# GpSimd scatter loops: repeated constant waits replaced by a small Pool instruction ahead of each batch of indirect DMAs

A Trainium2 kernel in raw Bass, reviewed for correctness before it was run.

## The reference

~~~python
import numpy as np
import jax
import jax.numpy as jnp
def _softmax(x, axis=-1):
    return jax.nn.softmax(x, axis=axis)
def _gelu(x):
    return jax.nn.gelu(x, approximate=True)
def _silu(x):
    return jax.nn.silu(x)
def _sigmoid(x):
    return jax.nn.sigmoid(x)
def _layernorm(x, axis=-1, eps=1e-05):
    m = jnp.mean(x, axis=axis, keepdims=True)
    v = jnp.var(x, axis=axis, keepdims=True)
    return (x - m) / jnp.sqrt(v + eps)
def _scatter_add(tgt, idx, src, axis=0):
    return tgt.at[idx].add(src)
def _segment_sum(src, seg, n):
    return jax.ops.segment_sum(src, seg, n)
kernel_name = 'mk_audio_tower_d2_tok_audfeat512_r4_273de5'
def setup_inputs(seed: int=0):
    np.random.seed(seed)
    _w = jnp.asarray
    def _rec_inputs():
        import jax
        import jax.numpy as jnp
        _rk = jax.random.key(seed)
        x = -0.000605797 + 1.00053 * jax.random.normal(jax.random.fold_in(_rk, 1), (32, 250, 64), jnp.float32)
        return x
    x = _rec_inputs()
    def _L0_tok_setup():
        import jax, jax.numpy as jnp
        import numpy as np
        PATCH_SIZES = [4, 8, 16]
        B, S, D, H = (32, 250, 64, 128)
        key = jax.random.key(seed)
        ks = jax.random.split(key, 8)
        inp = {'x': jax.random.normal(ks[0], (B, S, D), dtype=jnp.float32)}
        for i, p in enumerate(PATCH_SIZES):
            fan_in = p * D
            inp[f'W{i}'] = jax.random.normal(ks[1 + 2 * i], (H, fan_in), dtype=jnp.float32) / np.sqrt(fan_in).astype(np.float32)
            inp[f'b{i}'] = jax.random.normal(ks[2 + 2 * i], (H,), dtype=jnp.float32) * 0.01
        inp['pos'] = jax.random.normal(ks[7], (1, 250, H), dtype=jnp.float32)
        return inp
    _L0_tok_all = _L0_tok_setup()
    _L0_tok_in = {k: v for k, v in _L0_tok_all.items() if k in ('W0', 'b0', 'W1', 'b1', 'W2', 'b2', 'pos')}
    del _L0_tok_all
    def _L0_attn_setup():
        import jax, jax.numpy as jnp
        import numpy as np
        DT = 0.01
        DAMP_MIN = 0.0005
        key = jax.random.key(seed)
        ks = jax.random.split(key, 6)
        B_batch, L, Din, N = (4, 1024, 128, 64)
        u = jax.random.normal(ks[0], (B_batch, L, Din), dtype=jnp.float32)
        A_real = jax.random.normal(ks[1], (N,), dtype=jnp.float32) * 0.1 - DAMP_MIN
        A_imag = jax.random.normal(ks[2], (N,), dtype=jnp.float32)
        B_mat = jax.random.normal(ks[3], (N, Din), dtype=jnp.float32) * 0.02
        C_mat = jax.random.normal(ks[4], (Din, N), dtype=jnp.float32) * 0.02
        D_vec = jax.random.normal(ks[5], (Din,), dtype=jnp.float32)
        return {'u': u, 'A_real': A_real, 'A_imag': A_imag, 'B_mat': B_mat, 'C_mat': C_mat, 'D_vec': D_vec}
    _L0_attn_all = _L0_attn_setup()
    _L0_attn_in = {k: v for k, v in _L0_attn_all.items() if k in ('A_real', 'A_imag', 'B_mat', 'C_mat', 'D_vec')}
    del _L0_attn_all
    def _L0_ffn_setup():
        import jax, jax.numpy as jnp
        import numpy as np
        B, S, D, E, O = (256, 64, 128, 16, 128)
        key = jax.random.key(seed)
        k_x, k_wg, k_bg, k_we, k_be = jax.random.split(key, 5)
        scale_g = 1.0 / np.sqrt(D)
        scale_e = 1.0 / np.sqrt(D)
        return {'x': jax.random.normal(k_x, (B, S, D), dtype=jnp.float32), 'Wg': jax.random.uniform(k_wg, (D, E), jnp.float32, -scale_g, scale_g), 'bg': jax.random.uniform(k_bg, (E,), jnp.float32, -scale_g, scale_g), 'We': jax.random.uniform(k_we, (E, D, O), jnp.float32, -scale_e, scale_e), 'be': jax.random.uniform(k_be, (E, O), jnp.float32, -scale_e, scale_e)}
    _L0_ffn_all = _L0_ffn_setup()
    _L0_ffn_in = {k: v for k, v in _L0_ffn_all.items() if k in ('Wg', 'bg', 'We', 'be')}
    del _L0_ffn_all
    def _L1_attn_setup():
        import jax, jax.numpy as jnp
        import numpy as np
        B, S, D = (8, 1024, 128)
        EPS = 1e-06
        def _forward(x_seq, Wq, bq, Wk, bk, Wv, bv, Wa, ba):
            q = jax.nn.relu(jnp.einsum('bsd,ed->bse', x_seq, Wq) + bq)
            k = jax.nn.relu(jnp.einsum('bsd,ed->bse', x_seq, Wk) + bk)
            v = jnp.einsum('bsd,ed->bse', x_seq, Wv) + bv
            a = jax.nn.sigmoid(jnp.einsum('bsd,ed->bse', x_seq, Wa) + ba)
            qs, ks_, vs, as_ = (jnp.swapaxes(t, 0, 1) for t in (q, k, v, a))
            def step(carry, inp):
                s, z = carry
                q_t, k_t, v_t, a_t = inp
                s = a_t[:, :, None] * s + k_t[:, :, None] * v_t[:, None, :]
                z = a_t * z + k_t
                num = jnp.einsum('bi,bij->bj', q_t, s)
                den = jnp.sum(q_t * z, axis=-1, keepdims=True) + EPS
                return ((s, z), num / den)
            s0 = jnp.zeros((x_seq.shape[0], x_seq.shape[2], x_seq.shape[2]), x_seq.dtype)
            z0 = jnp.zeros((x_seq.shape[0], x_seq.shape[2]), x_seq.dtype)
            _, ys = jax.lax.scan(step, (s0, z0), (qs, ks_, vs, as_))
            return jnp.swapaxes(ys, 0, 1)
        key = jax.random.key(seed)
        ks = jax.random.split(key, 9)
        scale = 1.0 / np.sqrt(D)
        inp = {'x_seq': jax.random.normal(ks[0], (B, S, D), dtype=jnp.float32), 'Wq': jax.random.uniform(ks[1], (D, D), jnp.float32, -scale, scale), 'bq': jax.random.uniform(ks[2], (D,), jnp.float32, -scale, scale), 'Wk': jax.random.uniform(ks[3], (D, D), jnp.float32, -scale, scale), 'bk': jax.random.uniform(ks[4], (D,), jnp.float32, -scale, scale), 'Wv': jax.random.uniform(ks[5], (D, D), jnp.float32, -scale, scale), 'bv': jax.random.uniform(ks[6], (D,), jnp.float32, -scale, scale), 'Wa': jax.random.uniform(ks[7], (D, D), jnp.float32, -scale, scale), 'ba': jax.random.uniform(ks[8], (D,), jnp.float32, -scale, scale)}
        return inp
    _L1_attn_all = _L1_attn_setup()
    _L1_attn_in = {k: v for k, v in _L1_attn_all.items() if k in ('Wq', 'bq', 'Wk', 'bk', 'Wv', 'bv', 'Wa', 'ba')}
    del _L1_attn_all
    def _L1_ffn_setup():
        import jax, jax.numpy as jnp
        import numpy as np
        CAPACITY_FACTOR = 1.2
        key = jax.random.key(seed)
        k1, k2, k3 = jax.random.split(key, 3)
        B, S, D, E = (8, 1024, 128, 16)
        x = jax.random.normal(k1, (B, S, D), dtype=jnp.float32)
        switch_w = jax.random.normal(k2, (E, D), dtype=jnp.float32) * 0.02
        switch_b = jnp.zeros((E,), dtype=jnp.float32)
        expert_w = jax.random.normal(k3, (E, D, D), dtype=jnp.float32) * 0.02
        expert_b = jnp.zeros((E, D), dtype=jnp.float32)
        return {'x': x, 'switch_w': switch_w, 'switch_b': switch_b, 'expert_w': expert_w, 'expert_b': expert_b}
    _L1_ffn_all = _L1_ffn_setup()
    _L1_ffn_in = {k: v for k, v in _L1_ffn_all.items() if k in ('switch_w', 'switch_b', 'expert_w', 'expert_b')}
    del _L1_ffn_all
    return {'x': x, 'L0_tok_W0': _L0_tok_in['W0'], 'L0_tok_b0': _L0_tok_in['b0'], 'L0_tok_W1': _L0_tok_in['W1'], 'L0_tok_b1': _L0_tok_in['b1'], 'L0_tok_W2': _L0_tok_in['W2'], 'L0_tok_b2': _L0_tok_in['b2'], 'L0_tok_pos': _L0_tok_in['pos'], 'L0_attn_A_real': _L0_attn_in['A_real'], 'L0_attn_A_imag': _L0_attn_in['A_imag'], 'L0_attn_B_mat': _L0_attn_in['B_mat'], 'L0_attn_C_mat': _L0_attn_in['C_mat'], 'L0_attn_D_vec': _L0_attn_in['D_vec'], 'L0_ffn_Wg': _L0_ffn_in['Wg'], 'L0_ffn_bg': _L0_ffn_in['bg'], 'L0_ffn_We': _L0_ffn_in['We'], 'L0_ffn_be': _L0_ffn_in['be'], 'L1_attn_Wq': _L1_attn_in['Wq'], 'L1_attn_bq': _L1_attn_in['bq'], 'L1_attn_Wk': _L1_attn_in['Wk'], 'L1_attn_bk': _L1_attn_in['bk'], 'L1_attn_Wv': _L1_attn_in['Wv'], 'L1_attn_bv': _L1_attn_in['bv'], 'L1_attn_Wa': _L1_attn_in['Wa'], 'L1_attn_ba': _L1_attn_in['ba'], 'L1_ffn_switch_w': _L1_ffn_in['switch_w'], 'L1_ffn_switch_b': _L1_ffn_in['switch_b'], 'L1_ffn_expert_w': _L1_ffn_in['expert_w'], 'L1_ffn_expert_b': _L1_ffn_in['expert_b']}
def reference(x, L0_tok_W0, L0_tok_b0, L0_tok_W1, L0_tok_b1, L0_tok_W2, L0_tok_b2, L0_tok_pos, L0_attn_A_real, L0_attn_A_imag, L0_attn_B_mat, L0_attn_C_mat, L0_attn_D_vec, L0_ffn_Wg, L0_ffn_bg, L0_ffn_We, L0_ffn_be, L1_attn_Wq, L1_attn_bq, L1_attn_Wk, L1_attn_bk, L1_attn_Wv, L1_attn_bv, L1_attn_Wa, L1_attn_ba, L1_ffn_switch_w, L1_ffn_switch_b, L1_ffn_expert_w, L1_ffn_expert_b):
    import jax
    import jax.numpy as jnp
    def _L0_tok_ref(x, W0, b0, W1, b1, W2, b2, pos):
        import jax, jax.numpy as jnp
        import numpy as np
        PATCH_SIZES = [4, 8, 16]
        B, S, D, H = (32, 250, 64, 128)
        Ws = [W0, W1, W2]
        bs = [b0, b1, b2]
        batch, seq_len, d = x.shape
        min_len = seq_len - max(PATCH_SIZES) + 1
        embs = []
        for p, W, b in zip(PATCH_SIZES, Ws, bs):
            idx = jnp.arange(min_len)[:, None] + jnp.arange(p)[None, :]
            win = x[:, idx, :]
            Wk = W.reshape(-1, p, d)
            embs.append(jnp.einsum('blpd,hpd->blh', win, Wk) + b)
        out = jnp.stack(embs, axis=1).mean(axis=1)
        return out + pos[:, :min_len, :]
    def _L0_attn_ref(u, A_real, A_imag, B_mat, C_mat, D_vec):
        import jax, jax.numpy as jnp
        import numpy as np
        DT = 0.01
        DAMP_MIN = 0.0005
        L = u.shape[1]
        a_real = -jnp.abs(A_real) - DAMP_MIN
        A = jax.lax.complex(a_real, A_imag)
        denom = 1.0 - DT * 0.5 * A
        A_bar = (1.0 + DT * 0.5 * A) / denom
        B_bar = DT * B_mat.astype(jnp.complex64) / denom[:, None]
        k = jnp.arange(L, dtype=jnp.float32)
        A_pow = A_bar[:, None] ** k[None, :]
        v = jnp.einsum('bld,nd->bln', u.astype(jnp.complex64), B_bar)
        n_fft = 2 * L
        v_f = jnp.fft.fft(v, n=n_fft, axis=1)
        k_f = jnp.fft.fft(A_pow.T, n=n_fft, axis=0)
        y = jnp.fft.ifft(v_f * k_f[None, :, :], axis=1)[:, :L, :]
        y_out = jnp.einsum('bln,dn->bld', y, C_mat.astype(jnp.complex64)).real
        return y_out + u * D_vec
    def _L0_ffn_ref(x, Wg, bg, We, be):
        import jax, jax.numpy as jnp
        import numpy as np
        B, S, D, E, O = (256, 64, 128, 16, 128)
        scores = jax.nn.softmax(jnp.mean(x, axis=1) @ Wg + bg, axis=-1)
        idx = jnp.argmax(scores, axis=-1)
        gate = jnp.take_along_axis(scores, idx[:, None], axis=-1)
        W_sel = We[idx]
        b_sel = be[idx]
        y = jnp.einsum('bsd,bdo->bso', x, W_sel) + b_sel[:, None, :]
        return gate[:, :, None] * y
    def _L1_attn_ref(x_seq, Wq, bq, Wk, bk, Wv, bv, Wa, ba):
        import jax, jax.numpy as jnp
        import numpy as np
        B, S, D = (8, 1024, 128)
        EPS = 1e-06
        def _forward(x_seq, Wq, bq, Wk, bk, Wv, bv, Wa, ba):
            q = jax.nn.relu(jnp.einsum('bsd,ed->bse', x_seq, Wq) + bq)
            k = jax.nn.relu(jnp.einsum('bsd,ed->bse', x_seq, Wk) + bk)
            v = jnp.einsum('bsd,ed->bse', x_seq, Wv) + bv
            a = jax.nn.sigmoid(jnp.einsum('bsd,ed->bse', x_seq, Wa) + ba)
            qs, ks_, vs, as_ = (jnp.swapaxes(t, 0, 1) for t in (q, k, v, a))
            def step(carry, inp):
                s, z = carry
                q_t, k_t, v_t, a_t = inp
                s = a_t[:, :, None] * s + k_t[:, :, None] * v_t[:, None, :]
                z = a_t * z + k_t
                num = jnp.einsum('bi,bij->bj', q_t, s)
                den = jnp.sum(q_t * z, axis=-1, keepdims=True) + EPS
                return ((s, z), num / den)
            s0 = jnp.zeros((x_seq.shape[0], x_seq.shape[2], x_seq.shape[2]), x_seq.dtype)
            z0 = jnp.zeros((x_seq.shape[0], x_seq.shape[2]), x_seq.dtype)
            _, ys = jax.lax.scan(step, (s0, z0), (qs, ks_, vs, as_))
            return jnp.swapaxes(ys, 0, 1)
        return _forward(x_seq, Wq, bq, Wk, bk, Wv, bv, Wa, ba)
    def _L1_ffn_ref(x, switch_w, switch_b, expert_w, expert_b):
        import jax, jax.numpy as jnp
        import numpy as np
        CAPACITY_FACTOR = 1.2
        B, S, D = x.shape
        E = switch_w.shape[0]
        N = B * S
        xf = x.reshape(N, D)
        logits = xf @ switch_w.T + switch_b
        probs = jax.nn.softmax(logits, axis=-1)
        route_probs = jnp.max(probs, axis=-1)
        routes = jnp.argmax(probs, axis=-1)
        oh = jax.nn.one_hot(routes, E, dtype=jnp.int32)
        pos = jnp.take_along_axis(jnp.cumsum(oh, axis=0), routes[:, None], axis=1)[:, 0] - 1
        capacity = int(CAPACITY_FACTOR * N / E)
        keep = pos < capacity
        buf = jnp.zeros((E, capacity, D), dtype=xf.dtype).at[routes, pos].set(xf)
        y = jnp.einsum('ecd,efd->ecf', buf, expert_w) + expert_b[:, None, :]
        gathered = y[routes, jnp.minimum(pos, capacity - 1)]
        out = jnp.where(keep[:, None], gathered, xf) * route_probs[:, None]
        return out.reshape(B, S, D)
    h = _L0_tok_ref(x, L0_tok_W0, L0_tok_b0, L0_tok_W1, L0_tok_b1, L0_tok_W2, L0_tok_b2, L0_tok_pos)
    h = h + _L0_attn_ref(_layernorm(h, axis=-1), L0_attn_A_real, L0_attn_A_imag, L0_attn_B_mat, L0_attn_C_mat, L0_attn_D_vec)
    h = h + _L0_ffn_ref(_layernorm(h, axis=-1), L0_ffn_Wg, L0_ffn_bg, L0_ffn_We, L0_ffn_be)
    h = h + _L1_attn_ref(_layernorm(h, axis=-1), L1_attn_Wq, L1_attn_bq, L1_attn_Wk, L1_attn_bk, L1_attn_Wv, L1_attn_bv, L1_attn_Wa, L1_attn_ba)
    h = h + _L1_ffn_ref(_layernorm(h, axis=-1), L1_ffn_switch_w, L1_ffn_switch_b, L1_ffn_expert_w, L1_ffn_expert_b)
    return h
_drawn_inputs = setup_inputs
def setup_inputs(seed=0):
    import zlib
    import numpy as np
    out = dict(_drawn_inputs(seed))
    spreads = {'L1_ffn_switch_b': (0.0, 0.304), 'L1_ffn_expert_b': (0.0, 0.8)}
    factors = {'L0_tok_b0': 8.0,
     'L0_tok_b1': 5.995,
     'L0_tok_b2': 7.855,
     'L0_attn_A_real': 8.0,
     'L0_attn_A_imag': 8.0,
     'L0_attn_B_mat': 8.0,
     'L0_attn_C_mat': 8.0,
     'L0_ffn_be': 23.005,
     'L1_attn_bq': 8.0,
     'L1_attn_bk': 8.0,
     'L1_attn_Wa': 6.32,
     'L1_attn_ba': 47.579,
     'L1_ffn_expert_w': 4.84}
    for name, (base, spread) in spreads.items():
        noise = np.random.default_rng([zlib.crc32(name.encode()), seed]).standard_normal(out[name].shape)
        drawn = base * np.exp(spread * noise) if base else spread * noise
        out[name] = jnp.asarray(drawn.astype(out[name].dtype))
    for name, factor in factors.items():
        out[name] = (out[name] * factor).astype(out[name].dtype)
    return out
~~~

## The kernel before

This version passed the check below.

Parts that the change does not touch are left out, as marked.

~~~python
from contextlib import ExitStack
import concourse.bass as bass
from concourse import mybir
ALU = mybir.AluOpType
ACT = mybir.ActivationFunctionType
AX_X = mybir.AxisListType.X
F32 = mybir.dt.float32
BF16 = mybir.dt.bfloat16
I32 = mybir.dt.int32
P = 128
B = 32
S_IN = 250
D_IN = 64
PATCH = 16
L = S_IN - PATCH + 1
BU = 2
W = BU * L
U = B // BU
NTOK = B * L
TAPS = PATCH // 2
XT = S_IN - 1
N_STATE = 64
E = 16
LN_EPS = 1e-5
ATTN_EPS = 1e-6
TILE = 128
TPB = 2
LP = TPB * TILE
NT = BU * TPB
RT = 94
RM = W // RT
CAP = int(1.2 * NTOK / E)
ET = 113
EM = -(-CAP // ET)
REGION = ET * EM
ROW = 2 * P + 2
NOWHERE = 1.0e6
DT = 0.01
DAMP_MIN = 0.0005
LN_EXP = "natural_log_exp_and_others"
WB_IN = 16 * 9
PADS = 2 * 4 + 2
R_STEPS = 15
LEVELS = [1, 2, 4, 8, 16]
CONSTS = [("ident", P), ("center", P), ("mean", P), ("ones", P), ("upper", P), ("diag32", 32)] + \
    [(f"level{s}", 32) for s in LEVELS] + [("first_wins", E), ("slot_base", E), ("expert_id", E), ("token", RM)]
C_OFF = {}
C_W = 0
for _n, _w in CONSTS:
    C_OFF[_n] = (C_W, C_W + _w)
    C_W += _w
def kernel_body(nc, ins, slots, out):
    ctx = ExitStack()
    with ctx:
        def sb(name, shape, dt=F32):
            return ctx.enter_context(nc.sbuf_tensor(name, shape, dt))
        def pb(name, n=1):
            return ctx.enter_context(nc.psum_tensor(name, [P, n, 512], F32))
        def sem(name):
            return ctx.enter_context(nc.semaphore(name))
        cst = sb("cst", [P, C_W])
        def const(name):
            a, b = C_OFF[name]
            return cst[:, a:b]
        h = sb("h", [P, NTOK])
        u2 = sb("u2", [P, NTOK])
        xin = [sb(f"xin{i}", [P, BU, XT]) for i in range(2)]
        wconv = sb("wconv", [P, TAPS, P])
        wconv1 = sb("wconv1", [P, TAPS // 2, P])
        wconv0 = sb("wconv0", [P, TAPS // 4, P])
        posb = sb("posb", [P, L])
        cols = sb("cols", [P, 16])
        ssm_in = sb("ssm_in", [P, P])
        ssm_out = sb("ssm_out", [P, P])
        tab = sb("tab", [P, 24])
        cosn = sb("cosn", [P, 256])
        sinn = sb("sinn", [P, 256])
        tmpn = sb("tmpn", [P, 256])
        tin = sb("tin", [P, L])
        tout = sb("tout", [P, L])
        decay = sb("decay", [P, BU, L])
        sq = sb("sq", [P, W])
        std = sb("std", [P, W])
        rstd = sb("rstd", [P, W])
        sq2 = sb("sq2", [P, W])
        std2 = sb("std2", [P, W])
        rstd2 = sb("rstd2", [P, W])
        u1 = sb("u1", [P, W])
        vin = sb("vin", [P, W])
        state = sb("state", [P, W])
        msum = sb("msum", [P, B])
        eps = sb("eps", [P, 1])
        wg = sb("wg", [P, E])
        gate_b = sb("gate_b", [B, E])
        be0 = sb("be0", [E, P])
        gs = sb("gs", [B, 8 * E])
        gT = sb("gT", [E, B])
        pick_f = sb("pick_f", [B, 1])
        pick = sb("pick", [1, B], I32)
        gate = sb("gate", [P, B])
        gbias = sb("gbias", [P, B])
        wsel = [sb(f"wsel{i}", [P, BU, P]) for i in range(2)]
        ffn = sb("ffn", [P, W])
        wqkav = sb("wqkav", [P, 4, P])
        bv = sb("bv", [P, P])
        u3 = sb("u3", [P, BU, LP])
        q = [sb(f"q{i}", [P, BU, LP]) for i in range(2)]
        k = [sb(f"k{i}", [P, BU, LP]) for i in range(2)]
        a = [sb(f"a{i}", [P, BU, LP]) for i in range(2)]
        v = [sb(f"v{i}", [P, NT, P + 1]) for i in range(2)]
        qs = sb("qs", [P, BU * LP])
        prod = {n: sb(f"prod{n}", [P, BU * LP // n]) for n in (2, 4, 8, 16, 32, 64)}
        near = sb("near", [P, NT, 32])
        attn = sb("attn", [P, BU, 3, P])
        den = sb("den", [P, BU, TPB])
        rden = sb("rden", [P, BU, TPB])
        mixed = sb("mixed", [P, NT, P])
        h3 = [sb(f"h3_{i}", [P, W]) for i in range(2)]
        u4 = sb("u4", [P, W])
        wswitch = sb("wswitch", [P, E])
        bswitch = sb("bswitch", [RT, E])
        upper_bf = sb("upper_bf", [RT, RT], BF16)
        ones_bf = sb("ones_bf", [RT, RT], BF16)
        r1 = {n: sb(f"r_{n}", [RT, RM, E]) for n in "logit shifted exps first cand rank ranked based".split()}
        onehot = sb("onehot", [RT, RM, E], BF16)
        r0 = {n: sb(f"r0_{n}", [RT, RM]) for n in "top best total prob rank base over slotf tok".split()}
        slot = [sb(f"slot{i}", [RT, RM], I32) for i in range(2)]
        seen = sb("seen", [RT, E])
        pay = [sb(f"pay{i}", [RT, RM, ROW]) for i in range(2)]
        plain = [sb(f"plain{i}", [RT, RM, P]) for i in range(2)]
        empty = sb("empty", [ET, EM, ROW])
        wexp = sb("wexp", [P, E, P])
        bexp = sb("bexp", [ET, E, P])
        rows = [sb(f"rows{i}", [ET, EM, ROW]) for i in range(2)]
        ut = sb("ut", [P, EM, ET])
        res = [sb(f"res{i}", [ET, EM, P]) for i in range(2)]
        where = [sb(f"where{i}", [ET, EM], I32) for i in range(2)]
        pair = [pb(f"pair{i}", 2) for i in range(4)]
        psH, psC, psV, psB, psY, psC2, psV2, psM = [p[:, i, :] for p in pair for i in range(2)]
        bk = [p[:, i, :] for p in pair for i in range(2)]
        near_ps, far_ps, route_ps = pair[1], pair[2], pair[3]
        names = """cst_in weights_in ssm_in_dma conv_w x0 x1 conv_done h0 cen1 sq1 var1 std1 rstd1 u1_ready bu vin_ready
            scan_done state_ready y1 dterm h1 cen2 sq2_ready var2 std2_ready rstd2_ready u2_ready msum_ready
            dve_setup tables eps_ready
            wb_in empty_ready prefilled route_bf pads_ready gate_pe gate_dve gate_act pick_ready
            wsel0 wsel1 ffn_y ffn_done h2 cen3 sq3 var3 ln3 rstd3 u3_ready q_mm k_mm a_mm v_mm q_ready k_ready a_ready v_ready
            qs_ready lv1 lv2 lv4 lv8 lv16 lv32 lv64 lv128 upd masked near_placed far_placed cross_placed
            av den_ready rden_ready mixed_ready mixed_T h3
            cen4 sq4 var4 ln4 rstd4 u4_ready r_dve ranks_read r_shifted exps_ready onehot_ready prob_ready
            u4T hT pay_u pay_h slot_ready plain_ready plain_out0 plain_out1 sent0 sent1
            rows0 rows1 rowsT ut_ready expert_y res_mm res_ready where_ready done0 done1""".split()
        s = {n: sem(n) for n in names}
        def units(eng, body, depth):
            peel = depth + depth % 2
            for u in range(peel):
                body(u, u % 2)
            with eng.Fori(peel // 2, U // 2) as k:
                body(2 * k, 0)
                body(2 * k + 1, 1)
            for u in range(U, U + depth):
                body(u, u % 2)
        def live(u, k=0):
            return not isinstance(u, int) or 0 <= u - k < U
        def need(eng, name, value):
            if not isinstance(value, int) or value > 0:
                eng.wait_ge(s[name], value)
        def dma_slot(eng, name, u, par):
            each = 16 * (RM if name == "sent" else 1)
            eng.wait_ge(s[f"{name}{par}"], u // 2 * each if isinstance(u, int) else (u - par) * (each // 2))
        def seg(t, u):
            return t[:, bass.ds(u * W, W)]
        def two(ap):
            return ap.rearrange("p (b t) -> p b t", b=BU)
        def near_at(n):
            bank, c = (0, n * P) if n < 2 else ((n + 1) % 2, 0)
            return near_ps[:, bank, c:c + P]
        block = ctx.enter_context(nc.Block())
        @block.sync
        def _(sp):
            sp.dma_start(wconv[:, :, :], ins["wconv2"]).then_inc(s["weights_in"], 16)
            sp.dma_start(wconv1[:, :, :], ins["wconv1"]).then_inc(s["weights_in"], 16)
            sp.dma_start(wconv0[:, :, :], ins["wconv0"]).then_inc(s["weights_in"], 16)
            sp.dma_start(cols[:, :], ins["cols"]).then_inc(s["weights_in"], 16)
            sp.dma_start(posb[:, :], ins["pos"]).then_inc(s["weights_in"], 16)
            def load_x(k, par):
                u = 2 * k + par
                need(sp, "conv_done", u - 1)
                sp.dma_start(xin[par][:, :, :], ins["x2"][:, bass.ds(u * BU, BU), :]).then_inc(s[f"x{par}"], 16)
            load_x(0, 0)
            sp.dma_start(cst[:, :], ins["cst"]).then_inc(s["cst_in"], 16)
            load_x(0, 1)
            for dst, name in ((wg, "wg"), (gate_b, "bg"), (be0, "be"), (bv, "bv"), (wswitch, "wswitch"),
                              (bswitch, "bswitch")):
                sp.dma_start(dst[:, :], ins[name]).then_inc(s["wb_in"], 16)
            sp.dma_start(wqkav[:, :, :], ins["wqkav"]).then_inc(s["wb_in"], 16)
            sp.dma_start(wexp[:, :, :], ins["wexp"]).then_inc(s["wb_in"], 16)
            sp.dma_start(bexp[:, :, :], ins["bexp"]).then_inc(s["wb_in"], 16)
            sp.dma_start(ssm_in[:, :], ins["ssm_in"]).then_inc(s["ssm_in_dma"], 16)
            sp.dma_start(ssm_out[:, :], ins["ssm_out"]).then_inc(s["ssm_in_dma"], 16)
            with sp.Fori(1, U // 2) as k:
                load_x(k, 0)
                load_x(k, 1)
            def load_expert(k, par):
                u = 2 * k + par
                need(sp, "ffn_y", u - 1)
                for b in range(BU):
                    e = sp.value_load(pick[0:1, bass.ds(u * BU + b, 1)], min_val=0, max_val=E - 1)
                    sp.dma_start(wsel[par][:, b, :], ins["we"][bass.ds(e, 1), :, :].rearrange("e d o -> (e d) o"))\
                      .then_inc(s[f"wsel{par}"], 16)
            def store_plain(k, par):
                u = 2 * k + par
                need(sp, "plain_ready", u + 1)
                sp.dma_start(out[bass.ds(u * W, W), :].rearrange("(m p) f -> p m f", p=RT), plain[par][:, :, :])\
                  .then_inc(s[f"plain_out{par}"], 16)
            sp.wait_ge(s["pick_ready"], 1)
            load_expert(0, 0)
            load_expert(0, 1)
            with sp.Fori(1, U // 2) as t:
                load_expert(t, 0)
                store_plain(t - 1, 0)
                load_expert(t, 1)
                store_plain(t - 1, 1)
            store_plain(U // 2 - 1, 0)
            store_plain(U // 2 - 1, 1)
            for par in range(2):
                sp.wait_ge(s[f"sent{par}"], 16 * RM * U // 2)
                sp.wait_ge(s[f"plain_out{par}"], 16 * U // 2)
            def load_rows(t, par):
                e = 2 * t + par
                need(sp, "res_ready", e - 1)
                need(sp, "where_ready", e - 1)
                sp.dma_start(rows[par][:, :, :], slots[bass.ds(e * REGION, REGION), :].rearrange("(p m) c -> p m c", m=EM))\
                  .then_inc(s[f"rows{par}"], 16)
            load_rows(0, 0)
            load_rows(0, 1)
            with sp.Fori(1, E // 2) as t:
                load_rows(t, 0)
                load_rows(t, 1)
        @block.gpsimd
        def _(pool):
            pool.memset(empty[:, :, :], 0.0).then_inc(s["empty_ready"], 1)
            pool.wait_ge(s["empty_ready"], 1)
            pool.memset(empty[:, :, ROW - 1:ROW], NOWHERE).then_inc(s["empty_ready"], 1)
            for t in q + k:
                pool.memset(t[:, :, L:LP], 0.0).then_inc(s["pads_ready"], 1)
            for t in a:
                pool.memset(t[:, :, L:LP], 1.0).then_inc(s["pads_ready"], 1)
            for t in v:
                pool.memset(t[:, :, P:P + 1], 1.0).then_inc(s["pads_ready"], 1)
            pool.memset(u3[:, :, L:LP], 0.0).then_inc(s["pads_ready"], 1)
            pool.memset(attn[:, :, :, :], 0.0).then_inc(s["pads_ready"], 1)
            pool.wait_ge(s["pads_ready"], PADS)
            def body(u, par):
                y = u - 2
                if live(y):
                    pool.wait_ge(s["prefilled"], 16 * E)
                    need(pool, "slot_ready", y + 1)
                    need(pool, "plain_ready", y + 1)
                    for m in range(RM):
                        pool.indirect_dma_start(
                            out=slots, out_offset=bass.IndirectOffsetOnAxis(ap=slot[par][:, m:m + 1], axis=0),
                            in_=pay[par][:, m, :], in_offset=None, bounds_check=E * REGION - 1, oob_is_err=False)\
                            .then_inc(s[f"sent{par}"], 16)
            pool.wait_ge(s["prefilled"], 16 * E)
            units(pool, body, 2)
            def scatter(t, par):
                e = 2 * t + par
                pool.wait_ge(s["plain_out0"], 16 * U // 2)
                need(pool, "res_ready", e + 1)
                need(pool, "where_ready", e + 1)
                for m in range(EM):
                    pool.indirect_dma_start(
                        out=out, out_offset=bass.IndirectOffsetOnAxis(ap=where[par][:, m:m + 1], axis=0),
                        in_=res[par][:, m, :], in_offset=None, bounds_check=NTOK - 1, oob_is_err=False)\
                        .then_inc(s[f"done{par}"], 16)
            for par in range(2):
                pool.wait_ge(s[f"plain_out{par}"], 16 * U // 2)
            with pool.Fori(0, E // 2) as t:
                scatter(t, 0)
                scatter(t, 1)
            for par in range(2):
                pool.wait_ge(s[f"done{par}"], 16 * EM * E // 2)
        @block.tensor
        def _(pe):
            pe.wait_ge(s["conv_w"], 1)
            def x_wait(u, par):
                if isinstance(u, int):
                    pe.wait_ge(s[f"x{par}"], 16 * (u // 2 + 1))
                else:
                    pe.wait_ge(s[f"x{par}"], (u - par) * 8 + 16)
            def conv(u, par, a, b):
                for j in range(a, b):
                    mm = pe.matmul(psH[:, 0:W], wconv[:, j, :], xin[par][:, :, 2 * j:2 * j + L],
                                   start=(j == 0), stop=(j == TAPS - 1))
                if b == TAPS:
                    mm.then_inc(s["conv_done"], 1)
            def body(u, par):
                v, y = u - 1, u - 2
                if live(y):
                    need(pe, "state_ready", y + 1)
                    need(pe, "h1", y)
                    pe.matmul(psY[:, 0:W], ssm_out[:, :], state[:, :], start=True, stop=True).then_inc(s["y1"], 1)
                if live(u):
                    x_wait(u, par)
                    need(pe, "h0", u)
                    conv(u, par, 0, 2)
                if live(v):
                    need(pe, "h0", v + 1)
                    need(pe, "u1_ready", v)
                    pe.matmul(psC[:, 0:W], const("center"), seg(h, v), start=True, stop=True).then_inc(s["cen1"], 1)
                if live(y):
                    need(pe, "h1", y + 1)
                    need(pe, "u2_ready", y)
                    pe.matmul(psC2[:, 0:W], const("center"), seg(h, y), start=True, stop=True).then_inc(s["cen2"], 1)
                if live(u):
                    conv(u, par, 2, 4)
                if live(v):
                    need(pe, "sq1", v + 1)
                    need(pe, "std1", v)
                    pe.matmul(psV[:, 0:W], const("mean"), sq[:, :], start=True, stop=True).then_inc(s["var1"], 1)
                if live(y):
                    need(pe, "sq2_ready", y + 1)
                    need(pe, "std2_ready", y)
                    pe.matmul(psV2[:, 0:W], const("mean"), sq2[:, :], start=True, stop=True).then_inc(s["var2"], 1)
                if live(u):
                    conv(u, par, 4, 6)
                if live(v):
                    need(pe, "u1_ready", v + 1)
                    need(pe, "vin_ready", v)
                    pe.matmul(psB[:, 0:W], ssm_in[:, :], u1[:, :], start=True, stop=True).then_inc(s["bu"], 1)
                if live(u):
                    conv(u, par, 6, 8)
            pe.wait_ge(s["cst_in"], 16)
            pe.wait_ge(s["ssm_in_dma"], 32)
            units(pe, body, 2)
            gps = bk[0]
            pe.wait_ge(s["wb_in"], WB_IN)
            pe.wait_ge(s["msum_ready"], U)
            pe.wait_ge(s["h0"], U)
            pe.wait_ge(s["vin_ready"], U)
            pe.wait_ge(s["h1"], U)
            pe.matmul(gps[0:B, 0:E], msum[:, :], wg[:, :], start=True, stop=True).then_inc(s["gate_pe"], 1)
            pe.wait_ge(s["gate_dve"], 2)
            pe.matmul(bk[1][0:E, 0:B], gs[:, 3 * E:4 * E], const("ident")[0:B, 0:B], start=True, stop=True)
            pe.matmul(bk[2][0:1, 0:B], pick_f[:, :], const("ident")[0:B, 0:B], start=True, stop=True)\
              .then_inc(s["gate_pe"], 1)
            pe.wait_ge(s["gate_dve"], 3)
            pe.matmul(bk[3][:, 0:B], const("ones")[0:E, :], gT[:, :], start=True, stop=True)
            pe.matmul(bk[4][:, 0:B], be0[:, :], gT[:, :], start=True, stop=True).then_inc(s["gate_pe"], 1)
            pe.wait_ge(s["gate_dve"], 4)
            pe.wait_ge(s["pads_ready"], PADS)
            pe.wait_ge(s["route_bf"], 2)
            def near_level(n, kk, qq):
                for m in range(NT):
                    for g in range(4):
                        at = m * TILE + 32 * g
                        mm = pe.matmul(near_at(n)[32 * g:32 * g + 32, m * 32:m * 32 + 32],
                                       kk[:, at:at + 32], qq[:, at:at + 32], start=True, stop=True)
                return mm
            def far_level(kk, size):
                for m in range(NT):
                    for at in range(0, TILE, 2 * size):
                        c = m * TILE + at
                        mm = pe.matmul(far_ps[at:at + size, 0, c + size:c + 2 * size], kk[:, c:c + size],
                                       qs[:, c + size:c + 2 * size], start=True, stop=True)
                return mm
            def body(u, par):
                v_, y = u - 1, u - 2
                vp = 1 - par
                kf = k[vp][:, :, :].rearrange("p b t -> p (b t)")
                qf = q[vp][:, :, :].rearrange("p b t -> p (b t)")
                if live(v_):
                    need(pe, "qs_ready", v_ + 1)
                    need(pe, "k_ready", v_ + 1)
                    need(pe, "q_ready", v_ + 1)
                    need(pe, "mixed_ready", v_)
                    near_level(0, kf, qf)
                    near_level(1, kf, qs).then_inc(s["lv1"], 1)
                if live(u):
                    if isinstance(u, int):
                        pe.wait_ge(s[f"wsel{par}"], 32 * (u // 2 + 1))
                    else:
                        pe.wait_ge(s[f"wsel{par}"], (u - par) * 16 + 32)
                    need(pe, "a_ready", u)
                    for b in range(BU):
                        mm = pe.matmul(bk[0][:, b * L:(b + 1) * L], wsel[par][:, b, :],
                                       u2[:, bass.ds(u * W + b * L, L)], start=True, stop=True)
                    mm.then_inc(s["ffn_y"], 1)
                for n, size in enumerate((2, 4, 8, 16)):
                    if live(v_):
                        need(pe, "upd", v_ * 7 + n + 1)
                        if n > 0:
                            need(pe, "masked", v_ * 6 + n + 1)
                        near_level(n + 2, kf, qs).then_inc(s[f"lv{size}"], 1)
                    if size == 2 and live(y):
                        need(pe, "h3", y + 1)
                        need(pe, "plain_ready", y)
                        pe.matmul(bk[6][:, 0:W], const("center"), h3[par][:, :], start=True, stop=True).then_inc(s["cen4"], 1)
                    if size == 4 and live(u):
                        need(pe, "h2", u + 1)
                        need(pe, "v_ready", u)
                        pe.matmul(bk[1][:, 0:W], const("center"), seg(h, u), start=True, stop=True).then_inc(s["cen3"], 1)
                    if size == 8 and live(y):
                        need(pe, "sq4", y + 1)
                        pe.matmul(bk[7][:, 0:W], const("mean"), sq2[:, :], start=True, stop=True).then_inc(s["var4"], 1)
                    if size == 16 and live(u):
                        need(pe, "sq3", u + 1)
                        need(pe, "ffn_done", u + 1)
                        pe.matmul(bk[0][:, 0:W], const("mean"), sq[:, :], start=True, stop=True).then_inc(s["var3"], 1)
                if live(v_):
                    need(pe, "upd", v_ * 7 + 5)
                    need(pe, "h3", v_)
                    far_level(kf, 32).then_inc(s["lv32"], 1)
                if live(y):
                    need(pe, "u4_ready", y + 1)
                    need(pe, "ln4", y + 1)
                    for m in range(RM):
                        mm = pe.matmul(bk[7][0:RT, m * E:(m + 1) * E], u4[:, m * RT:(m + 1) * RT], wswitch[:, :],
                                       start=True, stop=True)
                    for m in range(RM):
                        dst = bk[6][0:RT, m * P:(m + 1) * P] if m < 4 else bk[7][0:RT, 384:512]
                        mm = pe.transpose(dst, u4[:, m * RT:(m + 1) * RT], const("ident"))
                    mm.then_inc(s["u4T"], 1)
                if live(v_):
                    need(pe, "upd", v_ * 7 + 6)
                    far_level(kf, 64).then_inc(s["lv64"], 1)
                if live(u):
                    need(pe, "u3_ready", u + 1)
                    need(pe, "ln3", u + 1)
                    pe.matmul(two(bk[0][:, 0:W]), wqkav[:, 0, :], u3[:, :, 0:L], start=True, stop=True).then_inc(s["q_mm"], 1)
                    pe.matmul(two(bk[1][:, 0:W]), wqkav[:, 1, :], u3[:, :, 0:L], start=True, stop=True).then_inc(s["k_mm"], 1)
                if live(v_):
                    need(pe, "upd", v_ * 7 + 7)
                    for b in range(BU):
                        mm = pe.matmul(far_ps[:, 1, b * P:(b + 1) * P], kf[:, b * LP:b * LP + TILE],
                                       qs[:, b * LP + TILE:(b + 1) * LP], start=True, stop=True)
                    mm.then_inc(s["lv128"], 1)
                if live(u):
                    need(pe, "q_ready", u + 1)
                    pe.matmul(two(bk[0][:, 0:W]), wqkav[:, 2, :], u3[:, :, 0:L], start=True, stop=True).then_inc(s["a_mm"], 1)
                    need(pe, "k_ready", u + 1)
                    for m in range(NT):
                        mm = pe.matmul(bk[1][:, m * P:(m + 1) * P], u3[:, m // TPB, (m % TPB) * TILE:(m % TPB + 1) * TILE],
                                       wqkav[:, 3, :], start=True, stop=True)
                    mm.then_inc(s["v_mm"], 1)
                if live(y):
                    need(pe, "onehot_ready", y + 1)
                    need(pe, "pay_u", y * RM + RM)
                    oh = onehot[:, :, :].rearrange("p m e -> p (m e)")
                    pe.matmul(bk[7][0:RT, 96:96 + RM * E], upper_bf[:, :], oh[:, 0:RM * E], start=True, stop=False,
                              skip_group_check=True)
                    for d in range(1, RM + 1):
                        mm = pe.matmul(bk[7][0:RT, 96 + d * E:96 + (RM + 1) * E], ones_bf[:, :], oh[:, 0:(RM + 1 - d) * E],
                                       start=False, stop=(d == RM), skip_group_check=True)
                    for m in range(RM):
                        dst = bk[6][0:RT, m * P:(m + 1) * P] if m < 4 else bk[7][0:RT, 384:512]
                        mm = pe.transpose(dst, h3[par][:, m * RT:(m + 1) * RT], const("ident"))
                    mm.then_inc(s["hT"], 1)
                if live(v_):
                    need(pe, "near_placed", v_ * 4 + 4)
                    need(pe, "far_placed", v_ * 3 + 3)
                    need(pe, "cross_placed", v_ + 1)
                    need(pe, "v_ready", v_ + 1)
                    for b in range(BU):
                        pe.matmul(near_ps[:, b, 0:P + 1], attn[:, b, 0, :], v[vp][:, b * TPB, :], start=True, stop=True)
                        pe.matmul(near_ps[:, b, P + 1:2 * P + 2], attn[:, b, 1, :], v[vp][:, b * TPB, :],
                                  start=True, stop=False)
                        mm = pe.matmul(near_ps[:, b, P + 1:2 * P + 2], attn[:, b, 2, :], v[vp][:, b * TPB + 1, :],
                                       start=False, stop=True)
                    mm.then_inc(s["av"], 1)
                    need(pe, "mixed_ready", v_ + 1)
# ... lines 472 to 503 left out
        def _(act):
            def body(u, par):
# ... lines 506 to 521 left out
                if live(y):
# ... lines 523 to 527 left out
                    act.activation(rstd2[:, :], std2[:, :], ACT.Exp, scale=-0.5).then_inc(s["rstd2_ready"], 1)
            act.wait_ge(s["empty_ready"], 2)
            for e in range(E):
                act.dma_start(slots[e * REGION:(e + 1) * REGION, :].rearrange("(p m) c -> p m c", m=EM), empty[:, :, :])\
                   .then_inc(s["prefilled"], 16)
            act.wait_ge(s["eps_ready"], 1)
            act.wait_ge(s["tables"], 1)
            act.activation(tab[:, 12:13], tab[:, 11:12], ACT.Sqrt).then_inc(s["tables"], 1)
            act.preload_act_table_set(LN_EXP)
            units(act, body, 2)
            act.wait_ge(s["gate_dve"], 1)
            act.activation(gs[:, 2 * E:3 * E], gs[:, E:2 * E], ACT.Exp).then_inc(s["gate_act"], 1)
            act.wait_ge(s["gate_dve"], 4)
            act.wait_ge(s["pads_ready"], PADS)
            def body(u, par):
                v_, y = u - 1, u - 2
# ... lines 544 to 627 left out
        def _(dve):
# ... lines 629 to 699 left out
            dve.wait_ge(s["cst_in"], 16)
            dve.tensor_copy(upper_bf[:, :], const("upper")[0:RT, 0:RT]).then_inc(s["route_bf"], 1)
            dve.memset(ones_bf[:, :], 1.0).then_inc(s["route_bf"], 1)
            def over_batches(ap):
                return ap.rearrange("p (a t) -> p a t", a=1).to_broadcast([P, BU, L])
# ... lines 705 to 748 left out
            g1 = lambda i: gs[:, 7 * E + i:7 * E + i + 1]
            dve.wait_ge(s["wb_in"], WB_IN)
            dve.wait_ge(s["gate_pe"], 1)
            then(stt(g(0), bk[0][0:B, 0:E], 1.0 / L, gate_b[:, :], ALU.mult, ALU.add))
            then(dve.tensor_reduce(g1(0), g(0), AX_X, ALU.max))
            ts(g(1), g(0), g1(0), None, ALU.subtract).then_inc(s["gate_dve"], 1)
            then(ts(g(4), g(0), g1(0), None, ALU.is_equal))
            then(tt(g(4), g(4), const("first_wins")[0:B, :], ALU.mult))
            then(dve.tensor_reduce(g1(1), g(4), AX_X, ALU.max))
            then(ts(g(4), g(4), g1(1), None, ALU.is_equal))
            dve.wait_ge(s["gate_act"], 1)
            then(dve.tensor_reduce(g1(2), g(2), AX_X, ALU.add))
            then(dve.reciprocal(g1(3), g1(2)))
            then(ts(g(3), g(4), g1(3), None, ALU.mult))
            then(tt(g(5), g(4), const("expert_id")[0:B, :], ALU.mult))
            dve.tensor_reduce(pick_f[:, :], g(5), AX_X, ALU.add).then_inc(s["gate_dve"], 1)
            dve.wait_ge(s["gate_pe"], 2)
            dve.tensor_copy(pick[:, :], bk[2][0:1, 0:B]).then_inc(s["pick_ready"], 1)
            dve.tensor_copy(gT[:, :], bk[1][0:E, 0:B]).then_inc(s["gate_dve"], 1)
            dve.wait_ge(s["gate_pe"], 3)
            then(dve.tensor_copy(gate[:, :], bk[3][:, 0:B]))
            dve.tensor_copy(gbias[:, :], bk[4][:, 0:B]).then_inc(s["gate_dve"], 1)
            then(dve.memset(seen[:, :], 0.0))
            then(dve.tensor_copy(r0["tok"][:, :], const("token")[0:RT, :]))
            dve.wait_ge(s["gate_dve"], 4)
            dve.wait_ge(s["pads_ready"], PADS)
            def halves(ap, size):
                x = ap.rearrange("p (n two c) -> p n two c", two=2, c=size)
# ... lines 777 to 943 left out
def kernel(**inputs):
# ... lines 945 to 959 left out
    arrays = {
# ... lines 961 to 963 left out
        "wg": i["L0_ffn_Wg"], "bg": np.tile(i["L0_ffn_bg"], (B, 1)), "be": i["L0_ffn_be"], "we": i["L0_ffn_We"],
        "bv": np.tile(i["L1_attn_bv"], (P, 1)),
        "wqkav": np.ascontiguousarray(np.stack([i[f"L1_attn_W{n}"].T for n in "qkav"], axis=1)),
        "wswitch": np.ascontiguousarray(i["L1_ffn_switch_w"].T), "bswitch": np.tile(i["L1_ffn_switch_b"], (RT, 1)),
        "wexp": np.ascontiguousarray(i["L1_ffn_expert_w"].transpose(2, 0, 1)),
        "bexp": np.tile(i["L1_ffn_expert_b"][None], (ET, 1, 1)),
# ... lines 970 to 974 left out
    for name, a in arrays.items():
        sent[f"in_{name}"] = a
        args[name] = nc.dram_tensor(f"in_{name}", a.shape, _mybir.dt.from_np(a.dtype), kind="ExternalInput").ap()
    slots = nc.dram_tensor("slots", (E * REGION, ROW), F32, kind="Internal").ap()
    out = nc.dram_tensor("out_0", (NTOK, P), F32, kind="ExternalOutput").ap()
# ... lines 980 to 982 left out
def constants():
# ... lines 984 to 988 left out
    parts = {
        "ident": eye, "center": eye - 1.0 / P, "mean": np.full((P, P), 1.0 / P), "ones": np.ones((P, P)),
        "upper": (p[:, None] <= p[None, :]), "diag32": j == t,
        "first_wins": np.tile(E - np.arange(E), (P, 1)), "slot_base": np.tile(np.arange(E) * REGION, (P, 1)), "expert_id": np.tile(np.arange(E), (P, 1)),
# ... lines 993 to 998 left out
~~~

## The change

Both GpSimd scatter loops repeated a constant wait (`prefilled` or `plain_out0`) on every trip, although GpSimd had already passed the same wait before the loop. The change drops those repeats. After the per-trip waits it places a tiny Pool add on a two-element scratch tile, `turn`, so that an engine instruction stands between the waits and the indirect DMAs. The scratch is zeroed once behind its own semaphore, and the add reads one column and writes the other, so no trip depends on an earlier result.

~~~diff
--- before.py
+++ after.py
@@ -127,8 +127,9 @@
         slot = [sb(f"slot{i}", [RT, RM], I32) for i in range(2)]
         seen = sb("seen", [RT, E])
         pay = [sb(f"pay{i}", [RT, RM, ROW]) for i in range(2)]
         plain = [sb(f"plain{i}", [RT, RM, P]) for i in range(2)]
+        turn = sb("turn", [1, 2])
         empty = sb("empty", [ET, EM, ROW])
         wexp = sb("wexp", [P, E, P])
         bexp = sb("bexp", [ET, E, P])
         rows = [sb(f"rows{i}", [ET, EM, ROW]) for i in range(2)]
@@ -141,9 +142,9 @@
         near_ps, far_ps, route_ps = pair[1], pair[2], pair[3]
         names = """cst_in weights_in ssm_in_dma conv_w x0 x1 conv_done h0 cen1 sq1 var1 std1 rstd1 u1_ready bu vin_ready
             scan_done state_ready y1 dterm h1 cen2 sq2_ready var2 std2_ready rstd2_ready u2_ready msum_ready
             dve_setup tables eps_ready
-            wb_in empty_ready prefilled route_bf pads_ready gate_pe gate_dve gate_act pick_ready
+            wb_in empty_ready turn_ready prefilled route_bf pads_ready gate_pe gate_dve gate_act pick_ready
             wsel0 wsel1 ffn_y ffn_done h2 cen3 sq3 var3 ln3 rstd3 u3_ready q_mm k_mm a_mm v_mm q_ready k_ready a_ready v_ready
             qs_ready lv1 lv2 lv4 lv8 lv16 lv32 lv64 lv128 upd masked near_placed far_placed cross_placed
             av den_ready rden_ready mixed_ready mixed_T h3
             cen4 sq4 var4 ln4 rstd4 u4_ready r_dve ranks_read r_shifted exps_ready onehot_ready prob_ready
@@ -249,14 +250,18 @@
                 pool.memset(t[:, :, P:P + 1], 1.0).then_inc(s["pads_ready"], 1)
             pool.memset(u3[:, :, L:LP], 0.0).then_inc(s["pads_ready"], 1)
             pool.memset(attn[:, :, :, :], 0.0).then_inc(s["pads_ready"], 1)
             pool.wait_ge(s["pads_ready"], PADS)
+            pool.memset(turn[:, :], 0.0).then_inc(s["turn_ready"], 1)
+            pool.wait_ge(s["turn_ready"], 1)
+            def gate_dmas():
+                pool.tensor_tensor(turn[:, 0:1], turn[:, 1:2], turn[:, 1:2], ALU.add)
             def body(u, par):
                 y = u - 2
                 if live(y):
-                    pool.wait_ge(s["prefilled"], 16 * E)
                     need(pool, "slot_ready", y + 1)
                     need(pool, "plain_ready", y + 1)
+                    gate_dmas()
                     for m in range(RM):
                         pool.indirect_dma_start(
                             out=slots, out_offset=bass.IndirectOffsetOnAxis(ap=slot[par][:, m:m + 1], axis=0),
                             in_=pay[par][:, m, :], in_offset=None, bounds_check=E * REGION - 1, oob_is_err=False)\
@@ -264,11 +269,11 @@
             pool.wait_ge(s["prefilled"], 16 * E)
             units(pool, body, 2)
             def scatter(t, par):
                 e = 2 * t + par
-                pool.wait_ge(s["plain_out0"], 16 * U // 2)
                 need(pool, "res_ready", e + 1)
                 need(pool, "where_ready", e + 1)
+                gate_dmas()
                 for m in range(EM):
                     pool.indirect_dma_start(
                         out=out, out_offset=bass.IndirectOffsetOnAxis(ap=where[par][:, m:m + 1], axis=0),
                         in_=res[par][:, m, :], in_offset=None, bounds_check=NTOK - 1, oob_is_err=False)\
~~~

## The check

The check is the build for the chip, then a run in the instruction-level simulator with its race detector on. The run must end, and the outputs must be finite and agree with the reference within bounds. The ways it can end:

A. it passes
B. a data race: two accesses to the same memory (SBUF, PSUM or DRAM) that nothing orders, a PSUM bank conflict among them
C. a semaphore race: a wait that different increments can meet, or an increment or clear that is not ordered with a wait and can change what the wait sees
D. deadlock or hang: instructions wait on each other for ever, whether the build finds the cycle, the simulator stops, or the run times out
E. NaN or inf turns up in an output or on the way
F. wrong values: finite, but they differ from the reference by more than the check allows
G. a read of memory that was never written or still holds another tile's data, or an access out of bounds
H. the build refuses the kernel: no space, an operand or instruction that the hardware rules do not allow, or a check of the builder such as low-precision accumulation
I. the chip stops the program with an error

## The review, before the run

**Removed `prefilled` wait.** The ScalarE queue fills `slots` with 16 DMAs, each raising `prefilled` by 16, for 256 in all. GpSimd still runs `pool.wait_ge(s["prefilled"], 16 * E)` once, directly before `units(pool, body, 2)`. Nothing refills `slots` later and the semaphore is never cleared. Every scatter is issued after that wait on the same queue, so the fill still precedes every scatter.

**Removed `plain_out0` wait.** The plain stores to `out` and the expert scatters to `out` hit the same DRAM rows, so order matters. The loop `for par in range(2): pool.wait_ge(s[f"plain_out{par}"], 16 * U // 2)` remains ahead of `pool.Fori(0, E // 2)`. It waits for 128 on each parity, which is eight stores of 16 each. The dropped wait covered parity 0 only, so it never carried the ordering alone.

**Per-trip data waits.** `slot_ready`, `plain_ready`, `res_ready` and `where_ready` keep their values and still stand before the DMAs. `pay`, `slot`, `res` and `where` therefore have the same producer edges. The `sent` and `done` counts are unchanged: 16·RM·8 = 640 and 16·EM·8 = 640 per parity, matching the final waits. The scratch add increments nothing and cannot disturb a count.

**New semaphore.** `turn_ready` has one increment, from the memset, and one waiter for 1. No other increment can meet that wait. The list grows from 113 names to 114, well under the 256 on the core.

**Deadlock.** The add waits for nothing beyond what the DMAs already waited for. `turn_ready` is met by an earlier Pool instruction. No new cross-engine edge exists, so no new cycle does.

**SBUF space.** The tiles sum to roughly 203,000 bytes per partition, the largest being `h` and `u2` at 30,080 each. Usable space is about 208 KiB. `turn` costs 8 bytes before padding, so it fits.

**Operands.** `turn` is fp32 in SBUF on one partition, and both inputs start on that partition. Elementwise `tensor_tensor` is a legal GpSimd instruction and no PSUM is touched.

**Uninitialised reads and numerics.** The memset covers both columns, and `pool.wait_ge(s["turn_ready"], 1)` orders it before the first add. Column 1 is never written again, so each add computes 0 + 0. No output depends on it.

**Port contention.** The Trainium skill's SBUF page says a GpSimd instruction that reads SBUF can block against VectorE through the shared port pair. That costs time and changes no result.

**Least trusted place.** `pool.tensor_tensor(turn[:, 0:1], turn[:, 1:2], turn[:, 1:2], ALU.add)` runs 16 times in the first phase and 16 in the second. Every run writes `turn[:, 0:1]`, and none raises a semaphore. Consecutive runs are a write after write on one engine, held only by Pool program order.

The kernel itself is careful in a similar spot. The two memsets of `empty` are separated by `pool.wait_ge(s["empty_ready"], 1)`. If the detector counts only semaphore edges between Pool instructions, this line is a race on the second trip.

Against that, there is no read after write between trips, because input and output columns are disjoint. The Trainium skill's GPSIMD page describes the Pool hazard as one core reading partitions that a different core wrote. Here one partition belongs to one core, which takes its instructions in order. On TensorE, the unsynchronised accumulating matmuls into `bk[7]` show that at least one engine's program order is accepted for overlapping writes. Same-engine write order is probably accepted here too, but no line of code closes the question.

Chances: A 0.59, B 0.32, C 0.01, D 0.02, E 0.005, F 0.01, G 0.01, H 0.03, I 0.005.

Forecast: A.

## The result

The version failed with a data race.

~~~text
RaceCondition: Single-core race (core 0)
WRITE(turn) without proper synchronization with prior op WRITE(turn) which is Pool instruction #19, but this WRITE is only synchronized with Pool instructions through #17.
Prior Instruction I-347 :  PL TensorTensor wait:S[plain_ready]>=R[Pool_tmp_343] out=[dt.float32@turn_set:[[2, 1], [1, 1]]] in=[dt.float32@turn_set+1:[[2, 1], [1, 1]], dt.float32@turn_set+1:[[2, 1], [1, 1]]] op=AluOpType.add 
Current Instruction I-365 :  PL TensorTensor wait:S[plain_ready]>=R[Pool_tmp_341] out=[dt.float32@turn_set:[[2, 1], [1, 1]]] in=[dt.float32@turn_set+1:[[2, 1], [1, 1]], dt.float32@turn_set+1:[[2, 1], [1, 1]]] op=AluOpType.add 
~~~

## The repair

A later version passed the same check. Against the failing version:

~~~diff
--- before.py
+++ after.py
@@ -247,38 +247,39 @@
             for t in a:
                 pool.memset(t[:, :, L:LP], 1.0).then_inc(s["pads_ready"], 1)
             for t in v:
                 pool.memset(t[:, :, P:P + 1], 1.0).then_inc(s["pads_ready"], 1)
             pool.memset(u3[:, :, L:LP], 0.0).then_inc(s["pads_ready"], 1)
             pool.memset(attn[:, :, :, :], 0.0).then_inc(s["pads_ready"], 1)
             pool.wait_ge(s["pads_ready"], PADS)
             pool.memset(turn[:, :], 0.0).then_inc(s["turn_ready"], 1)
             pool.wait_ge(s["turn_ready"], 1)
-            def gate_dmas():
-                pool.tensor_tensor(turn[:, 0:1], turn[:, 1:2], turn[:, 1:2], ALU.add)
+            def gate_dmas(n):
+                need(pool, "turn_ready", n + 1)
+                pool.tensor_tensor(turn[:, 0:1], turn[:, 1:2], turn[:, 1:2], ALU.add).then_inc(s["turn_ready"], 1)
             def body(u, par):
                 y = u - 2
                 if live(y):
                     need(pool, "slot_ready", y + 1)
                     need(pool, "plain_ready", y + 1)
-                    gate_dmas()
+                    gate_dmas(y)
                     for m in range(RM):
                         pool.indirect_dma_start(
                             out=slots, out_offset=bass.IndirectOffsetOnAxis(ap=slot[par][:, m:m + 1], axis=0),
                             in_=pay[par][:, m, :], in_offset=None, bounds_check=E * REGION - 1, oob_is_err=False)\
                             .then_inc(s[f"sent{par}"], 16)
             pool.wait_ge(s["prefilled"], 16 * E)
             units(pool, body, 2)
             def scatter(t, par):
                 e = 2 * t + par
                 need(pool, "res_ready", e + 1)
                 need(pool, "where_ready", e + 1)
-                gate_dmas()
+                gate_dmas(U + e)
                 for m in range(EM):
                     pool.indirect_dma_start(
                         out=out, out_offset=bass.IndirectOffsetOnAxis(ap=where[par][:, m:m + 1], axis=0),
                         in_=res[par][:, m, :], in_offset=None, bounds_check=NTOK - 1, oob_is_err=False)\
                         .then_inc(s[f"done{par}"], 16)
             for par in range(2):
                 pool.wait_ge(s[f"plain_out{par}"], 16 * U // 2)
             with pool.Fori(0, E // 2) as t:
                 scatter(t, 0)
~~~

## Why

**The fault.** The line at fault is the body of `gate_dmas()`: `pool.tensor_tensor(turn[:, 0:1], turn[:, 1:2], turn[:, 1:2], ALU.add)`. Every call writes the same element, `turn[:, 0:1]`. It carries no `.then_inc`, and nothing in the loop waits for that write to finish.

**How the message comes about.**
- The memset of `turn` raises `turn_ready`, and `pool.wait_ge(s["turn_ready"], 1)` waits for it. That is the last Pool wait on a Pool completion before the scatter loop.
- The peeled calls `body(0, 0)` and `body(1, 1)` have y = -2 and -1, so `live(y)` is false and no add is issued.
- The `Fori` starts at k = 1. On that first trip its two bodies give y = 0 and y = 1, each with one add.
- Between the two adds stand five indirect DMAs (RM = 470 / 94 = 5) and the waits on `slot_ready` and `plain_ready`. The DMAs raise `sent0` or `sent1`, which GpSimd does not wait on. The other waits show that the payload is ready, not that the earlier add has written.

The second add therefore writes `turn` with no proof that the first has landed. The message says this: the prior write is Pool instruction #19, and the current one is ordered only after Pool instructions through #17. The address `turn_set` is column 0, and the inputs at `turn_set+1` are column 1. It is a write after a write and nothing else, because column 1 is never rewritten.

Both reported adds wait on `plain_ready` against a register. That places them in the first loop's `Fori`: the tail calls have integer bounds, and the second loop waits on other names. That they belong to the first trip, y = 0 and y = 1, is an inference. That pair is already unordered, and it comes first.

**The repair.** Two lines remove the fault. The add gains `.then_inc(s["turn_ready"], 1)`, and `need(pool, "turn_ready", n + 1)` stands before it. The calls pass `gate_dmas(y)` and `gate_dmas(U + e)` so that the count runs on through both phases.

The memset leaves the count at 1. The add for y = 0 waits for 1 and leaves 2, and the add for y = 15 waits for 16 and leaves 17. In the second phase e = 0 waits for 17, and e = 15 waits for 32 and leaves 33. Each wait can be met only when every earlier add has completed, and the chain waits only on earlier Pool instructions, so it adds no cycle.

This is a cure of the ordering: each write now follows the completion of the last one. The adds in the second loop had the same defect. The failing run did not report them, and the repair covers them too.

**What has nothing to do with it.** The dropped `prefilled` and `plain_out0` waits stay dropped in the version that passes. The first `pool.wait_ge(s["turn_ready"], 1)` is unchanged, and the wait for n = 0 now repeats it.

**Not settled.** How the tool numbers Pool instructions is not shown, so #17 and #19 are not tied to lines here. Giving each call its own column, or removing the add, might also clear the report; not run.

## On a chip

Harm on a chip is unlikely, so this looks like the checker's objection only. Both writes store 0 + 0 to one element that nothing reads, and the Trainium skill's GPSIMD Engine Reference places the unsynchronised Pool hazard between different cores, while a one-partition tile belongs to one core. This rests on that page and the code; no chip run is shown.

## The review in hindsight

The review named the right line and the right mechanism, a write after a write with no semaphore, gave B 0.32, and still forecast A. The step that went wrong is "Same-engine write order is probably accepted here too". It carried over to GpSimd what the accumulating matmuls into `bk[7]` show for TensorE, without checking that the engines are treated alike.

Better evidence lay on GpSimd itself, and the review had quoted it. `pool.memset(empty[:, :, :], 0.0)` and the memset of `empty[:, :, ROW - 1:ROW]` are two overlapping Pool writes, and `pool.wait_ge(s["empty_ready"], 1)` stands between them. That is the same shape as two calls of `gate_dmas()`, on the same engine, with the wait the new code lacks.

The review also argued from which core owns the partition. That answers whether a chip would go wrong, while the check asks whether a completion orders the two writes. Its statement "no line of code closes the question" was true, and beside the memsets of `empty` it argued for more weight on B than 0.32. The checks of the dropped waits, the `sent` and `done` counts and the uninitialised reads were right. The semaphore list was miscounted: it grows from 111 names to 112, which leaves that conclusion unchanged.

## What to carry to other kernels

When a helper instruction is added inside a loop on GpSimd, check its output against its own output on the previous call. If two calls write the same bytes, the second needs a wait that proves the first complete, or an explicit drain between them, even when the value is never used. Do not infer that Pool program order will be accepted because TensorE's is. A count shared by two loops must run on without a gap, as `y` and then `U + e` do here.
